# A change to a kernel

A Trainium2 kernel in raw Bass. Each change is traced through the code before it is run; then its result is given, and at the end why.

## The inputs

From the reference program:

~~~python
kernel_name = 'mk_flamingo_gated_d4_seqx_r8_96be85'
~~~

The reference program's inputs, by name, type and shape:

~~~text
x: float32 [4, 256, 256]
ctx_1024: float32 [4, 256, 128]
g_xattn: float32 [4]
g_ffn: float32 [4]
L0_xattn_Wq: float32 [128, 128]
L0_xattn_bq: float32 [128]
L0_xattn_Wk: float32 [128, 128]
L0_xattn_bk: float32 [128]
L0_ffn_gate_w: float32 [64, 256]
L0_ffn_w_gate: float32 [64, 256, 128]
L0_ffn_w_up: float32 [64, 256, 128]
L0_ffn_w_down: float32 [64, 128, 256]
L1_xattn_in_proj_w: float32 [256, 128]
L1_xattn_conv_w: float32 [256, 4]
L1_xattn_conv_b: float32 [256]
L1_xattn_x_proj_w: float32 [40, 256]
L1_xattn_dt_proj_w: float32 [256, 8]
L1_xattn_dt_proj_b: float32 [256]
L1_xattn_A_log: float32 [256, 16]
L1_xattn_D: float32 [256]
L1_ffn_A: float32 [64, 16, 256]
L1_ffn_B: float32 [64, 256, 16]
L1_ffn_W: float32 [256, 256]
L1_ffn_bias: float32 [256]
L2_xattn_Wq: float32 [256, 2048]
L2_xattn_Wk: float32 [128, 2048]
L2_xattn_Wv: float32 [128, 2048]
L2_xattn_Wo: float32 [2048, 256]
L2_xattn_gq: float32 [128]
L2_xattn_gk: float32 [128]
L2_ffn_Wr: float32 [8, 256]
L2_ffn_Wg: float32 [8, 176, 256]
L2_ffn_Wu: float32 [8, 176, 256]
L2_ffn_Wd: float32 [8, 256, 176]
L2_ffn_Wsg: float32 [352, 256]
L2_ffn_Wsu: float32 [352, 256]
L2_ffn_Wsd: float32 [256, 352]
L3_xattn_in_proj_w: float32 [256, 128]
L3_xattn_conv_w: float32 [256, 1, 4]
L3_xattn_conv_b: float32 [256]
L3_xattn_x_proj_w: float32 [40, 256]
L3_xattn_dt_proj_w: float32 [256, 8]
L3_xattn_dt_proj_b: float32 [256]
L3_xattn_A_log: float32 [256, 16]
L3_xattn_D: float32 [256]
L3_ffn_gate_w: float32 [32, 256]
L3_ffn_Wg: float32 [32, 256, 96]
L3_ffn_Wu: float32 [32, 256, 96]
L3_ffn_Wd: float32 [32, 96, 256]
L3_ffn_cWg: float32 [16, 256, 128]
L3_ffn_cWu: float32 [16, 256, 128]
L3_ffn_cWd: float32 [16, 128, 256]
~~~

## The kernel

This version passes the check below. Parts that the changes do not touch are left out, as marked.

~~~python
from contextlib import ExitStack
import concourse.bass as bass
from concourse import mybir
F32 = mybir.dt.float32
BF16 = mybir.dt.bfloat16
I32 = mybir.dt.int32
U32 = mybir.dt.uint32
ALU = mybir.AluOpType
ACT = mybir.ActivationFunctionType
AX_X = mybir.AxisListType.X
ds = bass.ds
P = 128
B, S, D = 4, 256, 256
C = 128
T = B * S
NT = T // P
HD = D // P
TPB = S // P
HALF = 512
# ... lines 20 to 24 left out
class Link:
    def __init__(self, eng, sem):
        self.eng, self.sem, self.base, self.i, self.per, self.n = eng, sem, 0, None, 0, 0
    def enter(self, i, per):
        self.i, self.per, self.n = i, per, 0
    def leave(self, turns):
        assert self.n == self.per, (self.n, self.per)
        self.base += turns * self.per
        self.i = None
    def __call__(self, ins):
        ins.then_inc(self.sem, 1)
        if self.i is None:
            self.base += 1
            self.eng.wait_ge(self.sem, self.base)
        else:
            self.n += 1
            self.eng.wait_ge(self.sem, self.i * self.per + (self.base + self.n))
def flamingo_kernel(nc, A, out):
    with ExitStack() as ctx:
        def sb(name, shape, dt=F32):
            return ctx.enter_context(nc.sbuf_tensor(name, shape, dt))
# ... lines 46 to 48 left out
        bank = [ctx.enter_context(nc.psum_tensor(f"bank{i}", [P, HALF], F32)) for i in range(8)]
        x = sb("x", [P, NT, D])
        y = sb("y", [P, NT, D])
        yT = sb("yT", [P, HD, T])
        ctxT = sb("ctxT", [P, T])
# ... lines 54 to 62 left out
        def area(at, *shape):
            n = 1
            for k in shape:
                n *= k
            assert at + n <= ARENA, (at, n)
            v = arena[:, at:at + n]
            if len(shape) == 2:
                v = v.rearrange("p (a b) -> p a b", a=shape[0])
            elif len(shape) == 3:
                v = v.rearrange("p (a b c) -> p a b c", a=shape[0], b=shape[1])
            return v
# ... lines 74 to 97 left out
        def prep_sp(sp):
# ... lines 99 to 105 left out
            sp.dma_start(gates[:, 0, :], A["g_xattn"].rearrange("(a n) -> a n", a=1).to_broadcast([P, LAYERS])).then_inc(s_ld_g, 16)
            sp.dma_start(gates[:, 1, :], A["g_ffn"].rearrange("(a n) -> a n", a=1).to_broadcast([P, LAYERS])).then_inc(s_ld_g, 16)
            ssm_loads_sp(sp)
        def prep_pool(pool):
            link = pool_link
            link(nc.gpsimd.memset(ident[:, :], 0.0))
            nc.gpsimd.affine_select(out=ident[:, :], in_=ident[:, :], compare_op=ALU.not_equal, fill=1.0, base=0,
                                    pattern=[[-1, P]], channel_multiplier=1).then_inc(s_const, 1)
            nc.gpsimd.memset(minus_half[:, :], -0.5).then_inc(s_const, 1)
        def prep_pe(pe, first, last_group):
            if first == 0:
                pe.wait_ge(s_const, 2)
            for n in range(first, last_group):
                blocks, dst = prep_groups[n]
# ... lines 120 to 137 left out
        def prep_act(act, first, last_group):
            for n in range(first, last_group):
                blocks, dst = prep_groups[n]
                act.wait_ge(s_prep_t, n + 1)
                nc.scalar.copy(dst, bank[n % 2][0:dst.shape[0], 0:dst.shape[1]]).then_inc(s_prep, 1)
# ... lines 143 to 151 left out
        def norm_stats(dve, tiles, updated, count):
            dve.wait_ge(updated, count)
            for i in tiles:
                last = nc.vector.bn_stats(stats[:, i, :], x[:, i, :])
            dve_link(last)
            for j in sorted({i // 2 for i in tiles if i % 2}):
# ... lines 158 to 162 left out
        def norm_dve(dve, k):
            for j in range(NT // 2):
                dve.wait_ge(s_rstd, NT // 2 * k + j + 1)
                for i in (2 * j, 2 * j + 1):
                    nc.vector.tensor_scalar(y[:, i, :], x[:, i, :], moments[:, i, 0:1], rstd[:, i:i + 1],
                                            ALU.subtract, ALU.mult).then_inc(s_y, 1)
# ... lines 169 to 190 left out
        def centered_dve(dve, rows):
# ... lines 192 to 194 left out
            nc.vector.tensor_scalar(rows, rows, moments[0:n, 0, 0:1], None, ALU.subtract).then_inc(s_center[0], 1)
# ... lines 196 to 222 left out
        DI, DS, DR, DC = 256, 16, 8, 4
        HC = DI // P
        NB = 4
        GB = DS // NB
        GROUPS = B * GB * HC
        PAD = 4 + S
        bc_rows = nc.dram_tensor("bc_rows", [2, B, 2 * DS, S], F32, kind="Internal").ap()
        ssm_y = sb("ssm_y", [P, 2, B, HC, S])
        at = SSM_AT
        ssm_delta = area(at, HC, T); at += HC * T
        ssm_du = area(at, HC, T); at += HC * T
# ... lines 234 to 243 left out
        ssm_v = area(at, HC, T); at += HC * T
        ssm_u = area(at, HC, T); at += HC * T
        ssm_lin = area(at, HC, T); at += HC * T
        ssm_e = area(at, HC, T); at += HC * T
# ... lines 248 to 259 left out
        x_dbl = sb("x_dbl", [DR + 2 * DS, T])
# ... lines 261 to 272 left out
        s_ssm_B = [sem(f"s_ssm_B{r}") for r in range(2)]
        s_ssm_C = [sem(f"s_ssm_C{r}") for r in range(2)]
# ... lines 275 to 295 left out
        def ssm_loads_sp(sp):
            for m, name in enumerate(SSM):
# ... lines 298 to 307 left out
                for dst, src in loads:
                    sp.dma_start(dst, src).then_inc(s_ld_ssm, 16)
# ... lines 310 to 380 left out
        def ssm_dt_act(act, m, c):
            nc.scalar.activation(ssm_y[:, m, :, c, :], ssm_u[:, c, :].rearrange("p (b l) -> p b l", b=B), ACT.Copy,
                                 scale=ssm_par[:, 2, m, c:c + 1])
            for h in range(2):
                cols = slice(h * HALF, (h + 1) * HALF)
# ... lines 386 to 389 left out
                act_link(nc.scalar.activation(ssm_e[:, c, cols], ssm_e[:, c, cols], ACT.Exp, scale=-1.0))
                nc.scalar.activation(ssm_delta[:, c, cols], ssm_e[:, c, cols], ACT.Copy, bias=2.0).then_inc(s_sp_e, 1)
# ... lines 392 to 417 left out
        def ssm_dt_part(dve, m, c, part):
# ... lines 419 to 423 left out
            if part < 2:
                cols = slice(part * HALF, (part + 1) * HALF)
# ... lines 426 to 441 left out
        def ssm_load_sp(sp, m, b, g):
            n = m * B * GB + b * GB + g
# ... lines 444 to 450 left out
        def ssm_row_sp(sp, m, b, g, k):
            dst, sems = ((ssm_B, s_ssm_B), (ssm_C, s_ssm_C))[k]
            src = bc_rows[m][ds(b, 1), k * DS + g * NB:k * DS + (g + 1) * NB, :].rearrange("a n l -> a (n l)")
            sp.dma_start(dst[:, g % 2, :], src.to_broadcast([P, NB * S])).then_inc(sems[g % 2], 16)
        def ssm_act(act, m, b, j):
            g, c = j // HC, j % HC
            q = m * GROUPS + b * GB * HC + j
# ... lines 458 to 463 left out
            for n in range(NB):
                last = nc.scalar.activation(ssm_decay[:, j % 2, n * S + 1:(n + 1) * S], ssm_delta[:, c, ds(b * S + 1, S - 1)],
                                            ACT.Exp, scale=ssm_A[:, m, c, NB * g + n:NB * g + n + 1])
            last.then_inc(s_ssm_decay, 1)
        def ssm_in_product(dve, m, b, j):
            g, c = j // HC, j % HC
            q = m * GROUPS + b * GB * HC + j
            turns = (m * B + b) * (GB // 2) + g // 2
            dve.wait_ge(s_ssm_B[g % 2], turns * 16 + 16)
            if not (isinstance(b, int) and m == 0 and b == 0 and j < 1):
                dve.wait_ge(s_ssm_h, q)
            nc.vector.tensor_tensor(ssm_in.rearrange("p (n l) -> p n l", n=NB),
                                    ssm_B[:, g % 2, :].rearrange("p (n l) -> p n l", n=NB),
                                    ssm_du[:, c, ds(b * S, S)].unsqueeze(1).to_broadcast([P, NB, S]),
                                    ALU.mult).then_inc(s_ssm_in, 1)
        def ssm_scan(dve, m, b, j):
            q = m * GROUPS + b * GB * HC + j
# ... lines 481 to 493 left out
        def ssm_hC(eng, ops, m, b, j):
            g = j // HC
            q = m * GROUPS + b * GB * HC + j
            turns = (m * B + b) * (GB // 2) + g // 2
            eng.wait_ge(s_ssm_h, q + 1)
            eng.wait_ge(s_ssm_C[g % 2], turns * 16 + 16)
            if not (isinstance(b, int) and b == 0 and j < 2):
                eng.wait_ge((s_ssm_sum, s_ssm_red)[m], b * GB * HC + (j - 1))
            ops.tensor_tensor(ssm_hC_buf[:, j % 2, :], ssm_h[:, j % 2, :], ssm_C[:, g % 2, :], ALU.mult).then_inc(s_ssm_hC, 1)
        def ssm_pe(pe, m, b, j):
            g, c = j // HC, j % HC
            q = m * GROUPS + b * GB * HC + j
# ... lines 506 to 508 left out
            for n in range(NB):
                last = nc.tensor.matmul(bank[6 + c][:, 0:S], ident[:, :], ssm_hC_buf[:, j % 2, n * S:(n + 1) * S],
                                        start=(g == 0 and n == 0), stop=(g == GB - 1 and n == NB - 1))
            last.then_inc(s_ssm_sum, 1)
        def ssm_out_pool(pool, m, b, j):
            c = j % HC
            q = b * GB * HC + j
# ... lines 516 to 526 left out
            else:
                pool.wait_ge(s_ssm_red, q - 1)
                add(acc, acc, parts[0], ALU.add).then_inc(s_ssm_some[0], 1)
                after(pool, s_ssm_some, b * (GB - 1) * HC + (j - HC + 1))
                add(acc, acc, parts[1], ALU.add).then_inc(s_ssm_red, 1)
        def ssm_out_dve(dve, m, b):
            for c in range(HC):
                dve.wait_ge(s_ssm_red, b * GB * HC + (GB - 1) * HC + c + 1)
                row = ssm_y[:, m, ds(b, 1), c, :].rearrange("p a l -> p (a l)")
                nc.vector.tensor_tensor(row, row, ssm_acc[:, c, :], ALU.add).then_inc(s_ssm_red_y, 1)
        def ssm_sum_dve(dve, m, b):
            dve.wait_ge(s_ssm_sum, m * GROUPS + (b + 1) * GB * HC)
# ... lines 539 to 545 left out
        s_z_x = sem("s_z_x")
# ... lines 547 to 551 left out
        def gated_dve(dve, m, k):
# ... lines 553 to 558 left out
            for b in range(B + 1):
# ... lines 560 to 563 left out
                if b:
                    dve.wait_ge(s_z_t, m * B + b)
                    rows = x[:, TPB * (b - 1):TPB * b, :].rearrange("p a n -> p (a n)")
                    nc.vector.scalar_tensor_tensor(out=rows, in0=bank[b % 2][:, :], scalar=tanh_g[:, 0, 2 * m + 1:2 * m + 2],
                                                   in1=rows, op0=ALU.mult, op1=ALU.add).then_inc(s_z_x, 1)
                    norm_stats(dve, range(TPB * (b - 1), TPB * b), s_z_x, m * B + b)
        def gated_pe(pe, m, turned=None):
            for b in range(B):
                pe.wait_ge(s_z_prod, m * B + b + 1)
                if b >= 2:
                    pe.wait_ge(s_z_x, m * B + b - 1)
# ... lines 575 to 581 left out
        att_q = area(0, T)
        att_k = area(T, T)
        att_e = area(2 * T, 2, TPB, S)
        att_T = area(2 * T + 2 * TPB * S, 2, TPB, S)
# ... lines 586 to 598 left out
        def l0x_pe(pe):
# ... lines 600 to 611 left out
            logits = pair_logits(bank[2], E0, gwT)
# ... lines 613 to 661 left out
        def l0x_act(act):
            for w in range(2):
                for h in range(2):
                    act.wait_ge(s_l0_qkp, 2 * w + h + 1)
                    dst = (att_q, att_k)[w][:, h * HALF:(h + 1) * HALF]
                    nc.scalar.activation(dst, bank[2 + 2 * w + h][:, :], ACT.Identity,
# ... lines 668 to 725 left out
            dve.wait_ge(s_l0_out, b + 1)
            if b == 0:
                dve.wait_ge(s_gate, 1)
            rows = x[:, TPB * b:TPB * (b + 1), :].rearrange("p a b -> p (a b)")
            nc.vector.scalar_tensor_tensor(out=rows, in0=bank[b % 2][:, :], scalar=tanh_g[:, 0, 0:1], in1=rows,
                                           op0=ALU.mult, op1=ALU.add).then_inc(s_l0_x, 1)
            norm_stats(dve, range(TPB * b, TPB * (b + 1)), s_l0_x, b + 1)
        E0, K0, CAP, F0 = 64, 8, 128, 128
        PAIRS = E0 // 2
        RING, WRING, TURN = 4, 8, 8
# ... lines 736 to 742 stand in the diff
        f0_eq = area(at, K0, E0); at += K0 * E0
        F0_W = at
        assert F0_W == F0_W_AT
        f0_wg = area(at, RING, 2, D); at += RING * 2 * D
        f0_wu = area(at, RING, 2, D); at += RING * 2 * D
        f0_wd = area(at, RING, 2, D); at += RING * 2 * D
        f0_xg = area(at, RING, 2, D); at += RING * 2 * D
        f0_xgT = area(at, 2, 2 * D); at += 2 * 2 * D
        f0_sg = area(at, 2, 2 * P); at += 2 * 2 * P
        f0_hT = area(at, 2, 2 * P); at += 2 * 2 * P
# ... lines 753 to 755 left out
        f0_more = area(F0_W, SUMS - 1, NT * D)
# ... lines 757 to 759 left out
        r_oc = arena[:, r_at:r_at + 2 * K0 * CAP].rearrange("p (r k c) -> p r k c", r=2, k=K0)
        r_eq = arena[:, r_at + 2 * K0 * CAP:r_at + 2 * K0 * (CAP + E0)].rearrange("p (r k e) -> p r k e", r=2, k=K0)
        f0_mask = sb("f0_mask", [P, NT, E0], BF16)
        tri = sb("tri", [P, P], BF16)
        ones_b = sb("ones_b", [P, P], BF16)
        iota_e = sb("iota_e", [P, E0])
        iota_c = sb("iota_c", [P, CAP])
        token_1 = sb("token_1", [P, NT])
        slots = sb("slots", [P, E0], I32)
# ... lines 769 to 771 left out
        slot_w = sb("slot_w", [P, E0])
        put = sb("put", [P, E0], I32)
        slot_none = sb("slot_none", [P, E0])
        none_row = sb("none_row", [P, 1])
# ... lines 776 to 798 left out
        s_f0_xgT = sem("s_f0_xgT")
        s_f0_gu = sem("s_f0_gu")
        s_f0_sg = sem("s_f0_sg")
        s_f0_h = sem("s_f0_h")
        s_f0_act = sem("s_f0_act")
        s_f0_d = sem("s_f0_d")
        s_f0_ye = sem("s_f0_ye")
        s_f0_sum = [sem(f"s_f0_sum{a}") for a in range(SUMS)]
        def f0_added(eng, m):
            eng.wait_ge(s_f0_sum[m % SUMS], 16 * (m // SUMS + 1))
# ... lines 809 to 815 stand in the diff
        todo = [w for c in range(HC) for w in f0_work[c]] + [("group", q // TURN, q % TURN) for q in range(GROUPS)]
        cost = [(6.5, 6.9, 3.7)[w[2]] if w[0] == "dt" else 4.75 for w in todo]
        share, spent, f0_work = sum(cost) / PAIRS, 0.0, [[] for n in range(PAIRS)]
        for n in range(PAIRS):
            while todo and (spent + cost[0] / 2 <= share * (n + 1) or n == PAIRS - 1):
                if f0_work[n] and todo[0][0] == "group" and todo[0][2] == 0 and n < PAIRS - 1:
                    break
                f0_work[n].append(todo.pop(0))
                spent += cost.pop(0)
        f0_groups = [[w[1:] for w in work if w[0] == "group"] for work in f0_work]
        START = min(n for n in range(PAIRS) if f0_groups[n])
        def f0_const_pool(pool):
            nc.gpsimd.memset(f0_zero, 0.0).then_inc(s_f0_zero, 1)
            nc.gpsimd.iota(none_row[:, :], [[1, 1]], base=T + 1, channel_multiplier=1, allow_small_or_imprecise_dtypes=True)
            pool_link(nc.gpsimd.memset(tri[:, :], 1.0))
            nc.gpsimd.affine_select(out=tri[:, :], in_=tri[:, :], compare_op=ALU.is_gt, fill=0.0, base=0,
                                    pattern=[[1, P]], channel_multiplier=-1)
# ... lines 833 to 838 stand in the diff
            def load(n):
                for m, name in enumerate(("L0_ffn_w_gate", "L0_ffn_w_up", "L0_ffn_w_down")):
                    if m < 2:
                        src = A[name].rearrange("e (p h) f -> p e (h f)", h=HD)
                    else:
                        src = A[name].rearrange("e f d -> f e d")
                    sp.dma_start(f0_weight(m, n), src[:, ds(2 * n, 2), :]).then_inc(s_f0_w[n % WRING], 16)
            return load
# ... lines 847 to 855 stand in the diff
                load(n)
            sp.wait_ge(s_l0_x, B)
            sp.dma_start(f0_sums[0][0:T, :].rearrange("(i p) d -> p i d", p=P), x[:, :, :]).then_inc(s_f0_init, 16)
            sp.wait_ge(s_y, 2 * NT)
            sp.dma_start(y_rows.rearrange("(i p) d -> p i d", p=P), y[:, :, :]).then_inc(s_f0_yrows, 16)
            for h in range(HD):
                sp.dma_start(l1_Brows.rearrange("p h (a r) -> p h a r", r=R1)[:, h, :, :],
                             A["L1_ffn_B"].rearrange("a (h p) r -> p h a r", p=P)[:, h, :, :]).then_inc(s_l1_ld, 16)
            sp.dma_start(l1_bias[:, :], A["L1_ffn_bias"].rearrange("(a n) -> a n", a=1).to_broadcast([P, D])).then_inc(s_l1_ld, 16)
            sp.wait_ge(s_f0_init, 16)
# ... lines 866 to 874 left out
            for n in range(PAIRS):
# ... lines 876 to 889 left out
                for b, j in f0_groups[n]:
                    g = b * GB + j // HC + 2
                    if j % HC == HC - 1 and g < B * GB:
                        ssm_load_sp(sp, 0, g // GB, g % GB)
            for m in range(E0 - SUMS, E0):
                f0_added(sp, m)
            sp.wait_ge(s_f0_d, PAIRS)
            for b in range(B):
                tiles = slice(TPB * b, TPB * (b + 1))
                for a, rows in enumerate(f0_sums[0:2]):
                    dst = x if a == 0 else f0_more[:, a - 1, :].rearrange("p (i d) -> p i d", d=D)
                    sp.dma_start(dst[:, tiles, :], rows[0:T, :].rearrange("(i p) d -> p i d", p=P)[:, tiles, :]
                                 ).then_inc(s_f0_more[b], 16)
        def f0_pool(pool):
            pool.wait_ge(s_f0_slots, 1)
            pool.wait_ge(s_f0_yrows, 16)
            def gather(n):
                if n >= RING:
                    pool.wait_ge(s_f0_T, n - RING + 1)
                for e in range(2):
                    nc.gpsimd.indirect_dma_start(
                        out=f0_xg[:, n % RING, e, :], out_offset=None, in_=y_rows,
                        in_offset=bass.IndirectOffsetOnAxis(ap=slots[:, 2 * n + e:2 * n + e + 1], axis=0),
                        oob_is_err=True).then_inc(s_f0_xg[n % RING], 16)
            def scatter(n):
                pool.wait_ge(s_f0_ye, n + 1)
                if n == 0:
                    pool.wait_ge(s_f0_clear, 16 * CLEARS)
                    pool.wait_ge(s_f0_init, 16)
                for e in range(2):
                    m = 2 * n + e
                    if m >= SUMS:
                        f0_added(pool, m - SUMS)
                    nc.gpsimd.indirect_dma_start(
                        out=f0_sums[m % SUMS], out_offset=bass.IndirectOffsetOnAxis(ap=put[:, m:m + 1], axis=0),
                        in_=f0_ye[:, n % RING, e * D:(e + 1) * D], in_offset=None, oob_is_err=True, compute_op=ALU.add).then_inc(s_f0_sum[m % SUMS], 16)
# ... lines 926 to 931 left out
        def f0_pe(pe):
            pe.wait_ge(s_f0_mask, 1)
            pe.wait_ge(s_f0_const, 1)
            for i in range(NT):
                for j in range(i + 1):
                    last = nc.tensor.matmul(bank[3][:, i * E0:(i + 1) * E0], tri[:, :] if j == i else ones_b[:, :],
                                            f0_mask[:, j, :], start=(j == 0), stop=(j == i))
            last.then_inc(s_f0_rank, 1)
            for i in range(NT):
# ... lines 941 to 946 left out
                for k in range(K0):
                    last = nc.tensor.matmul(bank[2][:, 0:2 * E0], r_oc[:, i % 2, k, :], r_rhs[:, i % 2, k, :],
# ... lines 949 to 1000 left out
        def f0_act_eng(act):
            act.wait_ge(s_f0_top, 1)
            for i in range(NT):
                last = nc.scalar.activation(f0_prob[:, i, :], bank[2][:, i * E0:(i + 1) * E0], ACT.Exp,
                                            bias=f0_top[:, i:i + 1], scale=rstd[:, i:i + 1], accum_out=f0_sum[:, i:i + 1])
# ... lines 1006 to 1008 left out
            for i in range(NT):
# ... lines 1010 to 1014 left out
                nc.scalar.activation(r_rhs[:, i % 2, :, 0:E0], r_eq[:, i % 2, :, :], ACT.Copy, scale=token_1[:, i:i + 1])
                for k in range(K0):
                    last = nc.scalar.activation(r_rhs[:, i % 2, k, E0:2 * E0], r_eq[:, i % 2, k, :], ACT.Copy,
                                                scale=f0_w[:, i, k:k + 1])
# ... lines 1019 to 1024 left out
            def silu(n, r, m):
# ... lines 1026 to 1028 left out
                nc.scalar.activation(f0_sg[:, m, :], bank[2 + m][:, 0:2 * P], ACT.Tanh,
                                     scale=0.5).then_inc(s_f0_sg, 1)
            def evict(n, r, m):
# ... lines 1032 to 1035 left out
                for e in range(2):
                    last = nc.scalar.activation(f0_ye[:, r, e * D:(e + 1) * D], bank[4 + m][:, e * D:(e + 1) * D], ACT.Copy,
                                                scale=slot_w[:, 2 * n + e:2 * n + e + 1])
                last.then_inc(s_f0_ye, 1)
            act.wait_ge(s_f0_clear, 16 * CLEARS)
# ... lines 1041 to 1054 left out
        def f0_more_act(act):
            for m in range(E0 - SUMS, E0):
                f0_added(act, m)
            for b in range(B):
                tiles = slice(TPB * b, TPB * (b + 1))
                more = f0_more[:, SUMS - 2, :].rearrange("p (i d) -> p i d", d=D)
                rows = f0_sums[SUMS - 1][0:T, :].rearrange("(i p) d -> p i d", p=P)
                nc.scalar.dma_start(more[:, tiles, :], rows[:, tiles, :]).then_inc(s_f0_more[b], 16)
        def f0_dve(dve):
# ... lines 1064 to 1073 left out
            dve_link(nc.vector.tensor_tensor(f0_prob[:, :, :], f0_prob[:, :, :],
                                             f0_sum[:, :].unsqueeze(2).to_broadcast([P, NT, E0]), ALU.mult))
# ... lines 1076 to 1088 left out
            dve.wait_ge(s_f0_clear, 16 * CLEARS)
            for i in range(NT):
                if i >= 2:
                    dve.wait_ge(s_f0_rhs, i - 1)
                nc.vector.tensor_tensor(r_eq[:, i % 2, :, :], iota_e[:, :].unsqueeze(1).to_broadcast([P, K0, E0]),
                                        f0_if[:, i, :].unsqueeze(2).to_broadcast([P, K0, E0]),
                                        ALU.is_equal).then_inc(s_f0_eq, 1)
                dve.wait_ge(s_f0_eq, i + 1)
                dve_link(nc.vector.tensor_tensor(
                    prod, r_eq[:, i % 2, :, :], bank[3][:, i * E0:(i + 1) * E0].unsqueeze(1).to_broadcast([P, K0, E0]),
# ... lines 1099 to 1102 left out
                nc.vector.tensor_tensor(r_oc[:, i % 2, :, :], iota_c[:, :].unsqueeze(1).to_broadcast([P, K0, CAP]),
                                        f0_pos[:, i, :].unsqueeze(2).to_broadcast([P, K0, CAP]),
                                        ALU.is_equal).then_inc(s_f0_oc, 1)
            dve.wait_ge(s_f0_place, NT)
            dve_link(nc.vector.tensor_scalar(slots[:, :], bank[2][:, 0:E0], 1.0, 0.0, ALU.subtract, ALU.max))
            dve.sem_inc(s_f0_slots, 1)
            dve.wait_ge(s_f0_const, 1)
            dve_link(nc.vector.tensor_scalar(slot_none[:, :], bank[2][:, 0:E0], 0.0, none_row[:, 0:1], ALU.is_equal, ALU.mult))
            nc.vector.scalar_tensor_tensor(out=put[:, :], in0=bank[2][:, 0:E0], scalar=-1.0, in1=slot_none[:, :],
                                           op0=ALU.add, op1=ALU.add)
            dve_link(nc.vector.tensor_scalar(slot_w[:, :], bank[2][:, E0:2 * E0], tanh_g[:, 1, 0:1], None, ALU.mult))
# ... lines 1114 to 1125 left out
            for n in range(PAIRS):
                mult(n, n % RING, n % 2)
                for kind, b, j in f0_work[n]:
                    if kind == "dt":
# ... lines 1130 to 1136 left out
            for b in range(B):
                dve.wait_ge(s_f0_more[b], 16 * SUMS)
                rows = x[:, TPB * b:TPB * (b + 1), :].rearrange("p a n -> p (a n)")
                more = f0_more[:, :, TPB * b * D:TPB * (b + 1) * D]
                dve_link(nc.vector.tensor_tensor(rows, rows, more[:, 0, :], ALU.add))
                nc.vector.tensor_tensor(rows, rows, more[:, 1, :], ALU.add).then_inc(s_f0_x, 1)
# ... lines 1143 to 1189 left out
        def turn_pe(pe, groups, banks, written, copied, loads={}):
            for n, (blocks, dst) in enumerate(groups):
                if n in loads:
                    (loaded, base), count = loads[n]
                    pe.wait_ge(loaded, base + count)
# ... lines 1195 to 1202 left out
        def turn_act(act, groups, banks, written, copied):
            for n, (blocks, dst) in enumerate(groups):
                act.wait_ge(written[0], written[1] + n + 1)
                nc.scalar.copy(dst, bank[banks[n % 2]][0:dst.shape[0], 0:dst.shape[1]]).then_inc(copied[0], 1)
# ... lines 1207 to 1209 left out
        def l1_prep_act(act):
            for n, (blocks, dst) in enumerate(l1_groups):
                act.wait_ge(s_l1_pt, n + 1)
                scaled = 4 <= n < 8
                nc.scalar.activation(dst, bank[(2, 3)[n % 2]][0:dst.shape[0], 0:dst.shape[1]], ACT.Copy,
                                     scale=1.0 / (K1 * K1) if scaled else 1.0).then_inc(s_l1_prep, 1)
        def l1_pe(pe):
# ... lines 1217 to 1231 left out
            for i in range(NT):
                dst = bank[i % 2][:, 0:D]
                if i >= 2:
                    pe.wait_ge(s_l1_x, i - 1)
                for h in range(HD):
                    nc.tensor.matmul(dst, yT[:, h, i * P:(i + 1) * P], l1_WT[:, h, :], start=(h == 0), stop=False)
# ... lines 1238 to 1247 left out
                for c in range(CH):
                    last = nc.tensor.matmul(dst, l1_PT[:, i % 2, c * P:(c + 1) * P], l1_BT[:, c, :],
# ... lines 1250 to 1270 left out
        def l1_dve(dve):
            V = nc.vector
            dve.wait_ge(s_z_x, B)
            norm_dve(dve, 3)
            def choose(i):
# ... lines 1276 to 1283 left out
                for q in range(2):
                    half = A1 // 2
                    last = V.tensor_tensor(l1_mv[:, q * HALF:(q + 1) * HALF].rearrange("p (a r) -> p a r", r=R1),
                                           bank[2 + 2 * (i % 2) + q][:, :].rearrange("p (a r) -> p a r", r=R1),
                                           l1_mask[:, i % 2, q * half:(q + 1) * half].unsqueeze(2).to_broadcast([P, half, R1]),
# ... lines 1289 to 1309 left out
        def l1_pool(pool):
# ... lines 1311 to 1313 left out
            pool_link(nc.gpsimd.tensor_tensor(l1_bias[:, :], l1_bias[:, :], tanh_g[:, 1, 1:2].to_broadcast([P, D]), ALU.mult))
            pool.wait_ge(s_y, 4 * NT)
            nc.gpsimd.tensor_tensor(x[:, :, :], x[:, :, :], l1_bias[:, :].unsqueeze(1).to_broadcast([P, NT, D]),
                                    ALU.add).then_inc(s_ones, 1)
            for i in range(NT):
# ... lines 1319 to 1323 left out
                nc.gpsimd.tensor_tensor(l1_P[:, i % 2, :].rearrange("p (a r) -> p a r", r=R1),
                                        l1_mask[:, i % 2, :].unsqueeze(2).to_broadcast([P, A1, R1]),
                                        l1_v[:, i % 2, :].unsqueeze(1).to_broadcast([P, A1, R1]),
# ... lines 1327 to 1337 left out
        x_kT = area(at, 2, T); at += 2 * T
        x_qT = area(at, 2, T); at += 2 * T
        x_qsq = area(at, T); at += T
# ... lines 1341 to 1376 left out
        def x_group(h):
            return divmod(h, GB * HC)
# ... lines 1379 to 1550 left out
        def x_act(act):
# ... lines 1552 to 1576 left out
            def wv_wo_copy(g, r):
                act.wait_ge(s_x_M, g + 1)
                after(act, s_x_wo, 4 * g - 4)
                nc.scalar.activation(x_M[:, r, :], bank[1][:, 0:D], ACT.Copy,
                                     scale=tanh_g[:, 0, 2:3]).then_inc(s_x_Mc[0], 1)
            def keys_turn_copy(g, r):
                if isinstance(g, int) and g == 0:
                    act.wait_ge(s_x_gqk, 1)
                for n in range(2):
                    act.wait_ge(s_x_kt, 2 * g + n + 1)
                    after(act, s_x_S, 4 * g - 4)
                    nc.scalar.activation(x_kT[:, r, n * HALF:(n + 1) * HALF], bank[n][:, :], ACT.Copy,
                                         scale=x_gqk[:, 0:1]).then_inc(s_x_kTc, 1)
# ... lines 1590 to 1615 left out
            def step(i, k, b, first=False):
# ... lines 1617 to 1621 left out
                for t in range(TPB):
                    last = nc.scalar.activation(x_P[:, b % 2, t * S:(t + 1) * S], bank[4 + b % 2][:, t * S:(t + 1) * S], ACT.Exp,
                                                bias=x_nb[:, b % 2, t:t + 1], scale=x_rq[:, k % 2, TPB * b + t:TPB * b + t + 1],
# ... lines 1625 to 1720 left out
        def x_pool(pool):
            def krms(g, r):
# ... lines 1723 to 1727 left out
                nc.gpsimd.tensor_tensor(rows, rows, x_rk[:, :].unsqueeze(2).to_broadcast([P, NT, P]),
# ... lines 1729 to 1750 left out
        g_wbc = area(at, 3, T); at += 3 * T
# ... lines 1752 to 1763 left out
        g_wT = ssm_y[0:E2, 0, :, :, :].rearrange(
            "p b c l -> p (b c l)")[:, 0:T]
        w_rows = nc.dram_tensor("w_rows", [E2, T], F32, kind="Internal").ap()
        def wait(eng, signal, value):
            eng.wait_ge(signal[0], signal[1] + value)
# ... lines 1769 to 1803 left out
        def g_load_sp(sp, k):
# ... lines 1805 to 1807 left out
            for w, kind in enumerate("gu"):
                if c < RC:
                    src = A["L2_ffn_W" + kind].rearrange("e f d -> (e f) d")[c * P:(c + 1) * P, :]
                else:
                    src = A["L2_ffn_Ws" + kind][(c - RC) * P:(c - RC) * P + rows, :]
# ... lines 1813 to 1846 left out
        def g_group(q):
            return divmod(q, GB * HC)
        def g_sp(sp):
# ... lines 1850 to 1862 left out
            def rows_load(m):
                r = m % 3
                for p0, p1, e in g_spans_of(m):
                    sp.dma_start(g_wbc[p0:p1, r, :], w_rows[e:e + 1, :].to_broadcast([p1 - p0, T])
# ... lines 1867 to 1948 left out
        def g_dve(dve):
# ... lines 1950 to 1955 left out
            V.tensor_tensor(g_p[:, :, :], logits, g_top[:, :].unsqueeze(2).to_broadcast([P, NT, E2]),
                            ALU.subtract).then_inc(s_g_top[0], 1)
# ... lines 1958 to 1961 left out
            dve_link(V.tensor_tensor(g_p[:, :, :], g_p[:, :, :], g_sum[:, :].unsqueeze(2).to_broadcast([P, NT, E2]), ALU.mult))
# ... lines 1963 to 1969 left out
            for i in range(NT):
                last = V.tensor_tensor(g_eq[:, i, :, :], iota_e[:, 0:E2].unsqueeze(1).to_broadcast([P, K2, E2]),
                                       g_idxf[:, i, 0:K2].unsqueeze(2).to_broadcast([P, K2, E2]), ALU.is_equal)
# ... lines 1973 to 2010 left out
            add(1)
        E3, F3, K3, GROUP3 = 32, 96, 4, 2
        E3S, F3S, SMALL = E3 // GROUP3, 128, 0.05
        TILES = T * K3 // P + E3
        RUN = (T * K3 - E3) // P + E3
        assert TILES == E0 and F3S == P and RUN < TILES
        at = 0
        e_w = arena[:, at:at + E3 * HD * 2 * F3].rearrange(
            "p (e h n) -> p e h n", e=E3, h=HD); at += E3 * HD * 2 * F3
        e_cw = arena[:, at:at + E3S * HD * 2 * F3S].rearrange("p (e h n) -> p e h n", e=E3S, h=HD); at += E3S * HD * 2 * F3S
# ... lines 2021 to 2027 stand in the diff
        e_xgT = scan_y[:, 4 * D:8 * D].rearrange("p (r n) -> p r n", r=4)
        e_sg = scan_y[:, 8 * D:10 * D].rearrange("p (r n) -> p r n", r=2)
        e_h = scan_y[:, 10 * D:12 * D].rearrange("p (r n) -> p r n", r=2)
        e_hT = scan_y[:, 12 * D:14 * D].rearrange("p (r n) -> p r n", r=2)
        e_ye = ctxT[:, :].rearrange("p (r n) -> p r n", r=4)
        e_eq = yT[:, 0, :].rearrange("p (i k e) -> p i k e", i=NT, k=K3)
        e_eq2 = yT[:, 1, :].rearrange("p (i k e) -> p i k e", i=NT, k=K3)
        e_cmp = yT[:, :, :].rearrange("p h n -> p (h n)").rearrange("p (t e) -> p t e", e=E3)
        e_mask = f0_mask[:, :, 0:E3]
        e_p = sb("e_p", [P, NT, E3])
# ... lines 2038 to 2041 left out
        e_wk = sb("e_wk", [P, NT, K3])
        e_wsum = sb("e_wsum", [P, NT])
        e_locf = sb("e_locf", [P, NT, K3])
        e_loc = sb("e_loc", [P, NT, K3], I32)
        e_low = sb("e_low", [P, NT, K3], I32)
        e_tot = sb("e_tot", [P, E3])
        e_ge = sb("e_ge", [P, E3, NT])
        e_tiles = sb("e_tiles", [P, E3])
        e_cum = sb("e_cum", [P, E3])
        e_tabm = e_sig[:, 0, :]
        e_tabc = e_wsum[:, 0:1]
        e_base = sb("e_base", [P, E3])
        e_tab = sb("e_tab", [1, TILES], I32)
        s_e_new = sem("s_e_new")
        s_e_tab_ready = sem("s_e_tab")
        s_center, s_e_tab = (s_e_tab_ready, 0), (s_e_tab_ready, 2)
        s_e_pad = sem("s_e_pad")
# ... lines 2059 to 2065 stand in the diff
        e_oc = scan_y[:, 0:2 * K3 * P].rearrange("p (r k c) -> p r k c", r=2, k=K3)
        e_ot = scan_y[:, 4 * D:4 * D + 2 * K3 * E0].rearrange("p (r k t) -> p r k t", r=2, k=K3)
        e_rhs = scan_y[:, 6 * D:6 * D + 4 * K3 * E0].rearrange("p (r k t) -> p r k t", r=2, k=K3)
        s_e_xg = [(s, 2 * 16 * PAIRS // RING) for s in s_f0_xg] + [(sem(f"s_e_xg{r}"), 0) for r in range(4, XR)]
        s_e_T, s_e_xgT, s_e_gu, s_e_sg, s_e_mul, s_e_Ht, s_e_d, s_e_ye = (
            (s, PAIRS) for s in (s_f0_T, s_f0_xgT, s_f0_gu, s_f0_sg, s_f0_h, s_f0_act, s_f0_d, s_f0_ye))
        s_e_hTc = (s_x_O, H * B)
        s_e_st = [(sem(f"s_e_st{r}"), 0) for r in range(4)]
# ... lines 2074 to 2079 stand in the diff
            for w, kind in enumerate("gu"):
                src = A["L3_ffn_" + name + kind].rearrange("e (h p) i -> p h e i", p=P)
                for h in range(HD):
                    sp.dma_start(dst[:, first:last, h, w * n:(w + 1) * n], src[:, h, first:last, :]).then_inc(s_e_ld[0], 16)
        def e_early_sp(sp):
            sp.wait_ge(s_ssm_red_y, B * HC)
            sp.dma_start(e_wd[0:F3, :, :], A["L3_ffn_Wd"].rearrange("e i n -> i e n")).then_inc(s_e_ld[0], 16)
            sp.dma_start(e_cwd, A["L3_ffn_cWd"].rearrange("e i n -> i e n")).then_inc(s_e_ld[0], 16)
            e_load_sp(sp, e_cw, F3S, "cW", E_EARLY, E3S)
        def e_sp(sp):
# ... lines 2090 to 2119 stand in the diff
                    if t >= XR:
                        wait(pool, s_e_T, t - XR + 1)
                    nc.gpsimd.indirect_dma_start(
                        out=e_xg[:, t % XR, :], out_offset=None, in_=y_rows,
                        in_offset=bass.IndirectOffsetOnAxis(ap=slots[:, t:t + 1], axis=0),
                        oob_is_err=True).then_inc(s_e_xg[t % XR][0], 16)
                if t >= LATE:
                    scatter(t - LATE)
        def e_route_pe(pe):
            logits = pair_logits(bank[2], E3, e_gwT)
            def rows_turn(b):
                pe.wait_ge(s_z_x, B + b + 1)
# ... lines 2132 to 2150 left out
            nc.tensor.matmul(bank[4][0:1, E3:E3 + TILES], e_tabc[0:TILES, :], ident[0:TILES, 0:TILES],
                             start=True, stop=True).then_inc(s_e_rank[0], 1)
            for i in range(NT):
                wait(pe, s_e_rhs, i + 1)
                wait(pe, s_e_oc, i + 1)
                for k in range(K3):
                    last = nc.tensor.matmul(bank[5][:, 0:2 * TILES], e_oc[:, i % 2, k, :], e_rhs[:, i % 2, k, :],
                                            start=(i == 0 and k == 0), stop=(i == NT - 1 and k == K3 - 1))
                last.then_inc(s_e_place[0], 1)
        def e_steps(eng, step):
            for k in range(XR):
                step(k, k, 0)
            with eng.Fori(1, TILES // XR - 1) as i:
                for k in range(XR):
                    step(i * XR + k, k, i)
            for t in range(TILES - XR, RUN + 2):
# ... lines 2167 to 2169 left out
        def e_pe(pe):
# ... lines 2171 to 2186 left out
            def gate_up(t, r, k):
# ... lines 2188 to 2192 left out
                for src, which, dst in ((e_w, e, to[:, :, 0:F3]), (e_cw, c, to[:, :, P:2 * P])):
                    for h in range(HD):
                        last = nc.tensor.matmul(dst, e_xgT[:, r, h * P:(h + 1) * P],
# ... lines 2196 to 2231 left out
                    down(t - 2, (k - 2) % 4, k - 2)
            e_steps(pe, step)
        def e_act(act):
            for b in range(B):
                rows_turn_act(act, b, 5, (3, 4))
            wait(act, s_e_top, 1)
            nc.scalar.activation(e_sig[:, :, :], e_pos[:, :, :], ACT.Exp, scale=-1.0).then_inc(s_e_exp[0], 1)
            act.wait_ge(s_e_new, 1)
            nc.scalar.activation(e_p[:, :, :], e_p[:, :, :], ACT.Exp).then_inc(s_e_exp[0], 1)
            for i in range(NT):
# ... lines 2242 to 2248 stand in the diff
                last.then_inc(s_e_rhs[0], 1)
            wait(act, s_e_ld, 16 * EL)
            flat = e_cwd.rearrange("p c n -> p (c n)")
            nc.scalar.mul(flat, flat, SMALL).then_inc(s_e_new, 1)
            def xgT_copy(t, r):
                wait(act, s_e_T, t + 1)
                if not (static(t) and t < 4):
                    wait(act, s_e_gu, t - 3)
                nc.scalar.copy(e_xgT[:, r, :], bank[r % 2][:, 0:2 * P]).then_inc(s_e_xgT[0], 1)
            def silu(t, r):
# ... lines 2259 to 2276 left out
        def e_dve(dve):
            V = nc.vector
            dve.wait_ge(s_z_x, 2 * B)
            norm_dve(dve, 7)
            wait(dve, s_e_logit, 1)
            V.tensor_tensor(e_pos[:, :, :], bank[2][:, 0:NT * E3].rearrange("p (i e) -> p i e", i=NT),
                            rstd[:, :].unsqueeze(2).to_broadcast([P, NT, E3]), ALU.mult).then_inc(s_e_top[0], 1)
            wait(dve, s_e_top, 1)
            dve_link(V.tensor_reduce(e_top[:, :], e_pos[:, :, :], AX_X, ALU.max))
            V.tensor_tensor(e_p[:, :, :], e_pos[:, :, :], e_top[:, :].unsqueeze(2).to_broadcast([P, NT, E3]),
                            ALU.subtract).then_inc(s_e_new, 1)
# ... lines 2288 to 2297 left out
            dve_link(V.tensor_tensor(e_eq, iota_e[:, 0:E3].unsqueeze(1).unsqueeze(1).to_broadcast([P, NT, K3, E3]),
                                     g_idxf[:, :, 0:K3].unsqueeze(3).to_broadcast([P, NT, K3, E3]), ALU.is_equal))
# ... lines 2300 to 2303 left out
            dve_link(V.tensor_tensor(e_eq2, e_eq, e_p[:, :, :].unsqueeze(2).to_broadcast([P, NT, K3, E3]), ALU.mult))
# ... lines 2305 to 2307 left out
            dve_link(V.scalar_tensor_tensor(out=e_wk[:, :, :], in0=e_wk[:, :, :], scalar=tanh_g[:, 1, 3:4],
                                            in1=e_wsum[:, :].unsqueeze(2).to_broadcast([P, NT, K3]), op0=ALU.mult, op1=ALU.mult))
            wait(dve, s_e_rank, 1)
            dve_link(V.tensor_scalar(e_tot[:, :], bank[4][:, 0:E3], 1.0 / P, None, ALU.mult))
            dve_link(V.tensor_tensor(e_ge[:, :, :], e_tot[:, :].unsqueeze(2).to_broadcast([P, E3, NT]),
                                     iota_e[:, 0:NT].unsqueeze(1).to_broadcast([P, E3, NT]), ALU.is_gt))
# ... lines 2314 to 2316 left out
            dve_link(V.tensor_scalar(e_tabm[:, :], e_cum[:, :], token_1[:, 0:1], None, ALU.is_lt))
            V.tensor_reduce(e_tabc[:, :], e_tabm[:, :], AX_X, ALU.add).then_inc(s_e_mask[0], 1)
            dve_link(V.tensor_tensor(e_base[:, :], e_cum[:, :], e_tiles[:, :], ALU.subtract))
            dve_link(V.tensor_scalar(e_base[:, :], e_base[:, :], float(P), None, ALU.mult))
            dve_link(V.tensor_tensor(e_pos[:, :, :], bank[3][:, 0:NT * E3].rearrange("p (i e) -> p i e", i=NT),
                                     e_base[:, :].unsqueeze(1).to_broadcast([P, NT, E3]), ALU.add))
            dve_link(V.tensor_tensor(e_eq2, e_eq, e_pos[:, :, :].unsqueeze(2).to_broadcast([P, NT, K3, E3]), ALU.mult))
            dve_link(V.tensor_reduce(e_locf[:, :, :], e_eq2, AX_X, ALU.add))
            dve_link(V.tensor_copy(e_loc[:, :, :], e_locf[:, :, :]))
            dve_link(V.tensor_scalar(e_low[:, :, :], e_loc[:, :, :], P - 1, None, ALU.bitwise_and))
            dve_link(V.tensor_scalar(e_loc[:, :, :], e_loc[:, :, :], P.bit_length() - 1, None, ALU.logical_shift_right))
            V.tensor_copy(e_lowf[:, :, :], e_low[:, :, :])
            dve_link(V.tensor_copy(e_hif[:, :, :], e_loc[:, :, :]))
            for b in (2, 3):
                last = V.memset(bank[b][:, :].rearrange("p (w n) -> p w n", w=2)[:, :, F3:P], 0.0)
            last.then_inc(s_e_pad, 1)
            for i in range(NT):
                if i >= 2:
                    wait(dve, s_e_rhs, i - 1)
# ... lines 2336 to 2349 stand in the diff
            dve.sem_inc(s_e_slots[0], 1)
            def mult(t, r):
                wait(dve, s_e_sg, t + 1)
                if not (static(t) and t < 2):
                    wait(dve, s_e_Ht, t - 1)
                V.tensor_tensor(e_h[:, r % 2, :], e_sg[:, r % 2, :], bank[2 + r % 2][:, 2 * P:4 * P], ALU.mult).then_inc(s_e_mul[0], 1)
            def evict(t, r, turns):
                wait(dve, s_e_d, t + 1)
                if not (static(t) and t < 4):
                    wait(dve, s_e_st[r], turns * 16)
                V.tensor_scalar(e_ye[:, r, :], bank[6 + r % 2][:, 0:D], slot_w[:, ds(t, 1)], None, ALU.mult).then_inc(s_e_ye[0], 1)
            def step(t, k, turns):
                if not (static(t) and t >= RUN):
                    mult(t, k % 4)
# ... lines 2364 to 2381 stand in the diff
        def _(sp):
            prep_sp(sp)
            f0_sp(sp)
            ssm_bc_sp(sp, 1)
            x_sp(sp)
            g_sp(sp)
            e_sp(sp)
            store_sp(sp)
        @block.gpsimd
        def _(pool):
# ... lines 2392 to 2450 left out
def kernel(**inputs):
# ... lines 2452 to 2457 left out
    for name in inputs:
        a = _np.ascontiguousarray(inputs[name])
        arrays[f"in_{name}_dram"] = a
        args[name] = nc.dram_tensor(f"in_{name}_dram", a.shape, _mybir.dt.from_np(a.dtype), kind="ExternalInput").ap()
    outs = []
    for i, (shape, dtype) in enumerate(_OUTS):
        dt = _mybir.dt.from_np(_np.dtype(dtype))
        outs.append(nc.dram_tensor(f"out_{i}_dram", shape, dt, kind="ExternalOutput").ap())
# ... lines 2466 to 2468 left out
~~~

## The check

Each version is built for the chip and then run in the instruction-level simulator with its race detector on. The run must end, and the outputs must be finite and agree with the reference within bounds. A version can fail by a data race, a semaphore race, a deadlock, NaN or inf, wrong values, a read of memory that it has not written, or a refusal by the build. The simulator fills memory that was never written with NaN and refuses most reads of bytes that still belong to an earlier tile. The race detector takes semaphore waits and drains, with what follows from them, as order. Queue order serves between TensorE's matmuls and transposes, except in the row-tile case below; on another engine it does not order a compute instruction's write after an earlier compute instruction's read, whatever the distance. It also counts as data races, when nothing orders them, two engines on one PSUM bank and 32-partition quadrant, reads included; two matmuls from different row tiles of one tiling mode into one bank and quadrant; and two Pool instructions in which different Q7 cores both read or both write the same 16 partitions, the cores being counted from each operand's start partition. A wait on an engine's compute instruction covers its earlier compute instructions. Most reads of SBUF or PSUM bytes last written under another tensor's name are refused, padding included.

## Change 1, to the kernel above

~~~diff
--- before.py
+++ after.py
@@ -736,7 +736,7 @@
         y_rows = nc.dram_tensor("y_rows", [T, D], F32, kind="Internal").ap()
         SUMS = 3
         f0_sums = [nc.dram_tensor(f"f0_sums{e}", [T + CAP, D], F32, kind="Internal").ap() for e in range(SUMS)]
-        e_sums = [nc.dram_tensor(f"e_sums{e}", [T + CAP, D], F32, kind="Internal").ap() for e in range(2)]
+        e_rows = nc.dram_tensor("e_rows", [4 * T + E0 * CAP, D], F32, kind="Internal").ap()
         at = 0
         f0_prob = area(at, NT, E0); at += NT * E0
         f0_left = area(at, NT, E0); at += NT * E0
@@ -809,7 +809,7 @@
         s_f0_zero = sem("s_f0_zero")
         s_f0_init = sem("s_f0_init")
         s_f0_clear = sem("s_f0_clear")
-        CLEARS = 8
+        CLEARS = 5
         s_f0_more = [sem(f"s_f0_more{b}") for b in range(B)]
         s_f0_x = sem("s_f0_x")
         f0_work = [[("dt", c, part) for part in range(3)] for c in range(HC)]
@@ -833,6 +833,9 @@
             nc.gpsimd.memset(ones_b[:, :], 1.0)
             nc.gpsimd.iota(iota_e[:, :], [[1, E0]], base=0, channel_multiplier=0, allow_small_or_imprecise_dtypes=True)
             nc.gpsimd.iota(iota_c[:, :], [[1, CAP]], base=0, channel_multiplier=0, allow_small_or_imprecise_dtypes=True)
+            nc.gpsimd.iota(e_tok[:, :, :], [[P * K3, NT], [1, K3]], base=1, channel_multiplier=K3,
+                           allow_small_or_imprecise_dtypes=True)
+            nc.gpsimd.iota(e_none[:, :], [[P, TILES]], base=K3 * T + 1, channel_multiplier=1, allow_small_or_imprecise_dtypes=True)
             nc.gpsimd.iota(token_1[:, :], [[P, NT]], base=1, channel_multiplier=1,
                            allow_small_or_imprecise_dtypes=True).then_inc(s_f0_const, 1)
         def f0_weights_sp(sp):
@@ -847,9 +850,9 @@
         def f0_sp(sp):
             load = f0_weights_sp(sp)
             sp.wait_ge(s_f0_zero, 1)
-            for rows in f0_sums[1:] + e_sums[1:]:
+            for rows in f0_sums[1:]:
                 sp.dma_start(rows[0:T, :].rearrange("(i p) d -> p i d", p=P), f0_zero).then_inc(s_f0_clear, 16)
-            for rows in f0_sums + e_sums:
+            for rows in f0_sums:
                 sp.dma_start(rows[T:T + CAP, :], f0_zero[:, 0, :]).then_inc(s_f0_clear, 16)
             sp.wait_ge(s_l0_out, B)
             for n in range(RING):
@@ -2021,7 +2024,7 @@
         e_wd = area(at, E3, D); at += E3 * D
         e_cwd = area(at, E3S, D); at += E3S * D
         assert at <= ARENA
-        e_more = area(0, NT, D)
+        e_more = area(0, NT, K3, D)
         XR = 8
         e_xg = y
         scan_y = ssm_y[:, :, :, :, :].rearrange("p m b c l -> p (m b c l)")
@@ -2059,7 +2062,6 @@
         s_e_logit, s_e_top, s_e_exp, s_e_mask, s_e_rank = (
             (s, 1) for s in (s_f0_logit, s_f0_top, s_f0_exp, s_f0_mask, s_f0_rank))
         s_e_yrows, s_e_slots = (s_f0_yrows, 16), (s_f0_slots, 2)
-        s_e_init = (s_f0_init, 16)
         s_e_ot, s_e_rhs, s_e_oc, s_e_place = (s_f0_eq, NT), (s_f0_rhs, NT), (s_f0_oc, NT), (s_f0_place, NT)
         e_lowf = sb("e_lowf", [P, NT, K3])
         e_hif = sb("e_hif", [P, NT, K3])
@@ -2074,6 +2076,8 @@
         s_e_ld = (s_x_w[0], 16 * H // 2)
         s_e_more = [(s, 16 * SUMS) for s in s_f0_more]
         s_e_x = (s_f0_x, B)
+        e_tok = sb("e_tok", [P, NT, K3])
+        e_none = sb("e_none", [P, TILES])
         EL = 14
         E_EARLY = -(-(SSM_AT - E3 * HD * 2 * F3) // (HD * 2 * F3S))
         def e_load_sp(sp, dst, n, name, first, last):
@@ -2090,30 +2094,22 @@
             wait(sp, s_g_x, 4)
             e_load_sp(sp, e_w, F3, "W", 0, E3)
             e_load_sp(sp, e_cw, F3S, "cW", 0, E_EARLY)
-            sp.wait_ge(s_z_x, 2 * B)
-            sp.dma_start(e_sums[0][0:T, :].rearrange("(i p) d -> p i d", p=P), x[:, :, :]).then_inc(s_e_init[0], 16)
             sp.wait_ge(s_y, 8 * NT)
             sp.dma_start(y_rows.rearrange("(i p) d -> p i d", p=P), y[:, :, :]).then_inc(s_e_yrows[0], 16)
             for r in range(4):
                 wait(sp, s_e_st[r], 16 * len(range(r, RUN, 4)))
-            for b in range(B):
-                tiles = slice(TPB * b, TPB * (b + 1))
-                for dst, rows in ((x, e_sums[0]), (e_more, e_sums[1])):
-                    sp.dma_start(dst[:, tiles, :], rows[0:T, :].rearrange("(i p) d -> p i d", p=P)[:, tiles, :]
-                                 ).then_inc(s_e_more[b][0], 16)
+            for i in range(NT):
+                sp.dma_start(e_more[:, i, :, :], e_rows[i * P * K3:(i + 1) * P * K3, :].rearrange("(p k) d -> p k d", k=K3)
+                             ).then_inc(s_e_more[i // TPB][0], 16)
         def e_pool(pool):
             norm_pool(pool, 7)
             wait(pool, s_e_slots, 1)
             wait(pool, s_e_yrows, 16)
             def scatter(t):
                 wait(pool, s_e_ye, t + 1)
-                if t >= 2:
-                    wait(pool, s_e_st[(t - 2) % 4], 16 * ((t - 2) // 4 + 1))
-                if t == 0:
-                    wait(pool, s_e_init, 16)
                 nc.gpsimd.indirect_dma_start(
-                    out=e_sums[t % 2], out_offset=bass.IndirectOffsetOnAxis(ap=put[:, t:t + 1], axis=0),
-                    in_=e_ye[:, t % 4, :], in_offset=None, oob_is_err=True, compute_op=ALU.add).then_inc(s_e_st[t % 4][0], 16)
+                    out=e_rows, out_offset=bass.IndirectOffsetOnAxis(ap=put[:, t:t + 1], axis=0),
+                    in_=e_ye[:, t % 4, :], in_offset=None, oob_is_err=True).then_inc(s_e_st[t % 4][0], 16)
             LATE = XR + 3
             for t in range(RUN + LATE):
                 if t < RUN:
@@ -2242,7 +2238,6 @@
                 wait(act, s_e_ot, i + 1)
                 if i >= 2:
                     wait(act, s_e_place, i - 1)
-                nc.scalar.activation(e_rhs[:, i % 2, :, 0:TILES], e_ot[:, i % 2, :, :], ACT.Copy, scale=token_1[:, i:i + 1])
                 for k in range(K3):
                     last = nc.scalar.activation(e_rhs[:, i % 2, k, TILES:2 * TILES], e_ot[:, i % 2, k, :], ACT.Copy,
                                                 scale=e_wk[:, i, k:k + 1])
@@ -2336,14 +2331,19 @@
                     wait(dve, s_e_place, i - 1)
                 V.tensor_tensor(e_ot[:, i % 2, :, :], iota_e[:, 0:TILES].unsqueeze(1).to_broadcast([P, K3, TILES]),
                                 e_hif[:, i, :].unsqueeze(2).to_broadcast([P, K3, TILES]), ALU.is_equal).then_inc(s_e_ot[0], 1)
+                wait(dve, s_e_ot, i + 1)
+                V.tensor_tensor(e_rhs[:, i % 2, :, 0:TILES], e_ot[:, i % 2, :, :],
+                                e_tok[:, i, :].unsqueeze(2).to_broadcast([P, K3, TILES]), ALU.mult)
                 V.tensor_tensor(e_oc[:, i % 2, :, :], iota_c[:, :].unsqueeze(1).to_broadcast([P, K3, P]),
                                 e_lowf[:, i, :].unsqueeze(2).to_broadcast([P, K3, P]), ALU.is_equal).then_inc(s_e_oc[0], 1)
             wait(dve, s_e_rank, 2)
             V.tensor_scalar(e_tab[:, :], bank[4][0:1, E3:E3 + TILES], float(E3 - 1), None, ALU.min).then_inc(s_e_tab[0], 1)
             wait(dve, s_e_place, NT)
-            dve_link(V.tensor_scalar(slots[:, :], bank[5][:, 0:TILES], 1.0, 0.0, ALU.subtract, ALU.max))
+            dve_link(V.tensor_scalar(put[:, :], bank[5][:, 0:TILES], 1.0, 0.0, ALU.subtract, ALU.max))
+            dve_link(V.tensor_scalar(slots[:, :], put[:, :], K3.bit_length() - 1, None, ALU.logical_shift_right))
             dve.sem_inc(s_e_slots[0], 1)
-            dve_link(V.tensor_scalar(slot_none[:, :], bank[5][:, 0:TILES], 0.0, none_row[:, 0:1], ALU.is_equal, ALU.mult))
+            dve_link(V.scalar_tensor_tensor(out=slot_none[:, :], in0=bank[5][:, 0:TILES], scalar=0.0, in1=e_none[:, :],
+                                            op0=ALU.is_equal, op1=ALU.mult))
             V.scalar_tensor_tensor(out=put[:, :], in0=bank[5][:, 0:TILES], scalar=-1.0, in1=slot_none[:, :],
                                    op0=ALU.add, op1=ALU.add)
             dve_link(V.tensor_copy(slot_w[:, :], bank[5][:, TILES:2 * TILES]))
@@ -2364,18 +2364,19 @@
                 if not (static(t) and t < 2):
                     evict(t - 2, (k - 2) % 4, turns * (XR // 4) + (k - 2) // 4)
             e_steps(dve, step)
-            for b in range(B):
-                wait(dve, s_e_more[b], 32)
-                rows = x[:, TPB * b:TPB * (b + 1), :].rearrange("p a n -> p (a n)")
-                more = e_more[:, TPB * b:TPB * (b + 1), :].rearrange("p a n -> p (a n)")
-                V.tensor_tensor(rows, rows, more, ALU.add).then_inc(s_e_x[0], 1)
+            for i in range(NT):
+                wait(dve, s_e_more[i // TPB], 16 * (i % TPB + 1))
+                four = e_more[:, i, :, :]
+                dve_link(V.tensor_tensor(four[:, 0:2, :], four[:, 0:2, :], four[:, 2:4, :], ALU.add))
+                dve_link(V.tensor_tensor(four[:, 0, :], four[:, 0, :], four[:, 1, :], ALU.add))
+                V.tensor_tensor(x[:, i, :], x[:, i, :], four[:, 0, :], ALU.add).then_inc(s_e_x[0], 1)
         s_out = sem("s_out")
         def store_sp(sp):
             rows = out.rearrange("b (h p) d -> p (b h) d", p=P)
-            for b in range(B):
-                wait(sp, s_e_x, b + 1)
-                sp.dma_start(rows[:, TPB * b:TPB * (b + 1), :], x[:, TPB * b:TPB * (b + 1), :]).then_inc(s_out, 16)
-            sp.wait_ge(s_out, 16 * B)
+            for i in range(NT):
+                wait(sp, s_e_x, i + 1)
+                sp.dma_start(rows[:, i, :], x[:, i, :]).then_inc(s_out, 16)
+            sp.wait_ge(s_out, 16 * NT)
         dve_link, pool_link, act_link = Link(nc.vector, s_dve), Link(nc.gpsimd, s_pool), Link(nc.scalar, s_act)
         block = ctx.enter_context(nc.Block())
         @block.sync
~~~

### Trace

1. The diff, in order.
- `e_sums` (two DRAM tensors) becomes `e_rows`, 4*1024+64*128 = 12288 rows.
- `CLEARS` goes 8 to 5, and the clear loops lose `e_sums`.
- Pool gains two iotas, `e_tok` [P,8,4] and `e_none` [P,64].
- `e_more` becomes `area(0, NT, K3, D)`. `s_e_init` goes.
- In `e_sp` the copy of x goes. The final loads become eight DMAs of [P,4,256], two per `s_e_more[b]`.
- `scatter` loses its waits on `s_e_st` and `s_e_init`, and its accumulate.
- ACT loses the write of `e_rhs[..., 0:TILES]`. DVE gains it as a multiply by `e_tok`.
- `slots` is derived from `put` by a shift. `slot_none` uses `e_none`.
- The final sum and the store run per tile i, through `s_e_more`, `s_e_x` and `s_out`.

2. Clears. `f0_sums[1:]` gives 2 DMAs and `f0_sums` gives 3, so 5 = `CLEARS`. All printed waits are `16 * CLEARS` = 80, the full total.

3. Constants. `e_tok` at (p,i,k) is 1 + 512i + k + 4p, which is 1 + 4*(128i+p) + k. `e_none` at (p,t) is 4097 + 128t + p. Both precede the `token_1` iota whose `then_inc(s_f0_const, 1)` covers earlier Pool instructions, and DVE waits `s_f0_const` in L0. They add 128 + 256 bytes per partition; the remaining SBUF total cannot be formed from the printed lines.

4. `e_rhs` handoff. For i=0, DVE writes `e_ot`, waits `s_e_ot` for 1, multiplies into `e_rhs[:,0,:,0:64]`, then writes `e_oc` with `s_e_oc`. PE waits both `s_e_rhs` and `s_e_oc` for i+1; the latter covers the earlier DVE multiply. ACT writes only columns 64:128. For i=2, DVE has waited `s_e_place` for 1, so PE is done with slot 0. Could DVE overwrite `e_ot` slot 0 at i=2 while its own multiply of i=0 still reads? At i=1 the wait on `s_e_ot` for 2 covers the earlier multiply, so that is ordered. At i=7 the same pattern holds with `s_e_place` 6.

5. Indices. A filled slot gives put = 4*token + k, at most 4095, and slots = put >> 2, at most 1023. An empty slot gives put = max(-1,0) = 0 and slots = 0, a valid row. The final `put` for an empty slot is 0 - 1 + 4097 + 128t + p = 4096+128t+p, at most 12287, inside 12288 rows. `dve_link` on the `slots` instruction completes its read of `put` before the rewrite. Each operation has one PSUM input at most, and the shift runs int32 to int32 as the `e_loc` line does.

6. Scatter with removed waits. Lost are the order of t behind t-2 and the wait on `s_e_init`. Destinations are now distinct: each (token,k) has one slot and each empty slot its own row, so no two scatters share a row. `e_ye[:, t%4]` is protected by `wait(dve, s_e_st[r], turns * 16)`: for tile 4, k=6, turns is 1, so 16. Through that evict and `s_e_ye`, scatter t+4 is issued only after t's 16 arrived, so each `s_e_st[r]` has one DMA in flight. Whether the race detector looks at actual rows is not shown; by actual addresses there is no overlap.

7. Final loads against scatters. RUN = 4064//128 + 32 = 31 + 32 = 63. SP waits `16 * len(range(r, 63, 4))`, the full totals 256,256,256,240, before any load. All 4096 rows at the front are written by then. `e_more` covers arena floats 0:8192, inside `e_w` (32*2*192 = 12288). Completed scatters imply evictions, down products and gate products for all 63 tiles, so `e_w` has no reader left.

8. The `x` copy removed: x stays in SBUF and the last add reads it. The removed `s_z_x` wait guarded only the removed DMA. Pool's and DVE's norm reads end before `s_y` 8*NT, which precedes `y_rows`, the gathers and the scatters.

9. Now the per-tile wait. SP issues, with no wait between,
`sp.dma_start(e_more[:, i, :, :], ...).then_inc(s_e_more[i // TPB][0], 16)`
for i = 0..7. The base is 48 after L0. For i=0 and i=1 both add 16 to `s_e_more[0]`: 48 to 80. DVE at i=0 does `wait(dve, s_e_more[i // TPB], 16 * (i % TPB + 1))`, which is ≥ 64; at i=1, ≥ 80. Can 64 be met other than by load 0 alone? Each DMA of 128 partitions is spread over 16 SDMA engines, each posting +1 as it finishes. Twelve increments of load 0 and four of load 1 make 64 while four engines' shares of load 0 have not landed. The Trainium skill's DMA page describes exactly this: with two DMAs in flight on one semaphore, a wait for the first 16 can pass early. It also states that queue position does not order completion.

10. Does another line close it? Between the two loads SP has no wait, and DVE waits on nothing else before reading `four`. The old code waited 32 over the base, the full total of both loads, so no mixture could satisfy it. The middle pair i=4,5 on `s_e_more[2]` and the last pair i=6,7 on `s_e_more[3]` have the same form: ≥ 64 with up to 80 reachable. The L0 users of these semaphores wait `16 * SUMS`, the full total, so that use is clean. The suspicion stands.

11. The sum itself. `four[0:2] += four[2:4]`, linked, then `four[0] += four[1]`, linked, then x add; no overlap between an output and a shifted input. `s_e_x` has base B=4 and SP waits i+1 above it, incremented by one in-order engine. `s_out` is waited only at 16*8 = 128, its full total.

12. Weighing. Routing, indices, pads, buffer reuse and store order all trace clean. The fault is the intermediate wait on `s_e_more[b]` with two DMAs in flight. It exists on every schedule, since nothing holds load 2b+1 behind DVE's wait for load 2b. The underlying data exposure, reading `e_more` early, follows from the same spot, but its form is a wait that different increments can meet. The forecast is a semaphore race at the end of L3.

Verdict before the run: it fails with a semaphore race (chance of passing: 8 in 100).

### Result

The version failed with a semaphore race.

~~~text
SemaphoreRace: DVE (I-8171) waits for semaphore $193 s_f0_more0 >= 64, which can be met by SP (I-588) (incremented it to 64) and also by SP (I-589) (incremented it to 80): on hardware the wait may pass after either.
~~~

## Trying a fix

Step 9 found this fault. The message's 64 is the base 48 plus DVE's 16 for the first tile of pair 0. I-588 and I-589 are that pair's two loads, raising `s_f0_more0` to 64 and 80. The repair must count both loads, so that no unfinished load is left outside the wait.

~~~diff
--- before.py
+++ after.py
@@ -2366,5 +2366,5 @@
             e_steps(dve, step)
             for i in range(NT):
-                wait(dve, s_e_more[i // TPB], 16 * (i % TPB + 1))
+                wait(dve, s_e_more[i // TPB], 16 * TPB)
                 four = e_more[:, i, :, :]
                 dve_link(V.tensor_tensor(four[:, 0:2, :], four[:, 0:2, :], four[:, 2:4, :], ALU.add))
~~~

Each tile now waits for 48 + 32 = 80, the full total of its pair's two loads, so neither load's increments can stand in for the other's. All four pairs share the line. The loads need nothing from these DVE adds, so no deadlock arises, and no space is added. The remaining risk is a fault that the first one hid, chiefly how the detector treats the unordered scatters into `e_rows`; their actual rows are distinct. Chance of passing: 86 in 100.

The patched version passed the check.

The run confirms that DVE's wait for both loads of a pair removes the race, and that the scatters into `e_rows` raise no second fault in the check; the patched version was not run on a chip. The patch cures the fault but adds more order than needed: the even tile of each pair now also waits for the odd tile's load. That overlap is given up; the adds and stores stay per tile. A semaphore per load would keep it, so a wait that counts both loads is not the only repair, as the text before the patch has it.

## Why change 1 failed

The message reports that either load's increments can meet the wait. The Trainium skill's DMA page gives the mechanism: two DMAs in flight on one semaphore can together meet a wait meant for the first. It advises one semaphore per in-flight slot. A wait for the full total of both loads is also safe. Before the change, DVE's wait of 32 over the base was that total. A chip would be exposed too: the page reports stale partitions on trn2 from such sharing. This kernel on a chip is not run.

The trace in hindsight. The forecast was right, and by the real cause. Steps 9 and 10 decided it, and both hold. Step 10 named the pairs i=4,5 and i=6,7; the pair i=2,3 has the same form. Step 6 left open whether the detector sees overlap between scatters into `e_rows`; the patched version keeps those scatters unchanged, so the check accepts them. Step 3 left the SBUF total unformed; the build of both versions settles it. Step 8 rested partly on the body of `norm_pool`, which is left out.

To carry over. When a change splits one full-total DMA wait into per-piece waits, check each wait for an intermediate value: every DMA on that semaphore that the wait does not count must be ordered after the wait, or after the completion of the DMAs that it counts.
